# A change to a kernel

A Trainium2 kernel in raw Bass. Each change is traced through the code before it is run; then its result is given, and at the end why.

## The inputs

From the reference program:

~~~python
kernel_name = 'mk_prb_d2_jaxref_r8_cd4c79'
~~~

The reference program's inputs, by name, type and shape:

~~~text
L0_attn_x: float32 [4, 512, 128]
L0_attn_Wq: float32 [512, 128]
L0_attn_Wk: float32 [512, 128]
L0_attn_Wv: float32 [1024, 128]
L0_ffn_gate_w: float32 [128, 8]
L0_ffn_gate_b: float32 [8]
L0_ffn_w1: float32 [8, 128, 512]
L0_ffn_b1: float32 [8, 512]
L0_ffn_w2: float32 [8, 512, 128]
L0_ffn_b2: float32 [8, 128]
L1_attn_Wq: float32 [64, 128]
L1_attn_Wk: float32 [64, 128]
L1_attn_Wphi: float32 [64]
L1_attn_Wy_w: float32 [128, 128]
L1_attn_Wy_b: float32 [128]
L1_attn_We_w: float32 [128, 64]
L1_attn_We_b: float32 [128]
L1_ffn_gate_w: float32 [128, 8]
L1_ffn_gate_b: float32 [8]
L1_ffn_w1: float32 [8, 128, 256]
L1_ffn_b1: float32 [8, 256]
L1_ffn_w2: float32 [8, 128, 256]
L1_ffn_b2: float32 [8, 256]
L1_ffn_wg: float32 [8, 256, 256]
L1_ffn_bg: float32 [8, 256]
L1_ffn_w3: float32 [8, 256, 128]
L1_ffn_b3: float32 [8, 128]
~~~

## The kernel

This version passes the check below. Parts that the changes do not touch are left out, as marked.

~~~python
from contextlib import ExitStack
import math
import concourse.bass as bass
from concourse import mybir
F32 = mybir.dt.float32
BF16 = mybir.dt.bfloat16
F16 = mybir.dt.float16
U32 = mybir.dt.uint32
ALU = mybir.AluOpType
ACT = mybir.ActivationFunctionType
AX = mybir.AxisListType
P = 128
B, N, D = 4, 512, 128
TOK = B * N
NT = TOK // P
TB = N // P
H, R = 8, 64
E = 8
# ... lines 19 to 26 left out
BLK = 64
PAIRS = BLK // 2
QUADS = 4
GROUPS = PAIRS // QUADS
# ... lines 31 to 51 left out
def first_max(dve, chain, values, desc, top, tie, rank, mask):
    chain.link(dve.reduce_max(top, values, axis=AX.X))
    chain.link(dve.tensor_tensor(tie, values, per_tile(top, E), ALU.is_equal))
    chain.link(dve.tensor_tensor(tie, tie, desc, ALU.mult))
    chain.link(dve.reduce_max(rank, tie, axis=AX.X))
    chain.link(dve.tensor_tensor(mask, desc, per_tile(rank, E), ALU.is_equal))
def norm_scale(dve, chain, x, stats, mv, std, rstd, var_ready, std_ready):
# ... lines 59 to 64 left out
    dve.tensor_scalar(std, mv[:, :, 1], LN_EPS, None, ALU.add).then_inc(var_ready, 1)
    dve.wait_ge(std_ready, 1)
    chain.link(dve.reciprocal(rstd, std))
def layers_kernel(nc, x, wqk, wv, gate0_w, gate0_b, w1, b1, w2, b2,
# ... lines 69 to 75 left out
    with ExitStack() as ctx:
        def sb(name, shape, dt=F32):
            return ctx.enter_context(nc.sbuf_tensor(name, shape, dt))
        g.x1 = sb("x1", [P, NT, D])
        g.xnT = sb("xnT", [P, TOK])
        g.ident = sb("ident", [P, P])
        g.share = sb("share", [P, NT, E])
        g.arena = sb("arena", [P, 2 * PAIRS * N])
        g.taken = 0
        def take(*shape, dt=F32):
# ... lines 86 to 88 left out
            assert g.taken <= 2 * PAIRS * N
# ... lines 90 to 93 left out
            elif len(shape) == 3:
                v = v.rearrange("p (a b c) -> p a b c", a=shape[0], b=shape[1])
            return v
        g.disp = nc.dram_tensor("disp", (SLOTS, D), F32, kind="Internal").ap()
        g.eout = nc.dram_tensor("eout", (SLOTS, D), F32, kind="Internal").ap()
        g.x_tiles = x.rearrange("b (t p) d -> p (b t) d", p=P)
        g.out_tiles = out.rearrange("b (t p) d -> p (b t) d", p=P)
        g.xn = take(NT, D)
        g.wqk_sb = take(H, P)
        g.wv_sb = take(H * D)
        g.w1_sb = take(E, F0)
        g.w2_sb = take(E, FT, D)
        g.b1_sb = take(E, FT)
        g.b2_sb = take(E, D)
        g.gathered = take(NT, D)
# ... lines 109 to 130 left out
def normalise_and_route(nc, g):
    with ExitStack() as ctx:
# ... lines 133 to 149 left out
        zeros = sb("zeros", [P, ST * D])
        gw = sb("gw", [P, E])
        psX = ctx.enter_context(nc.psum_tensor("psX", [P, 4, 512], F32))
# ... lines 153 to 163 left out
        def _(sp):
            sp.dma_start(g.x1[:], g.x_tiles).then_inc(x_in, 16)
# ... lines 166 to 179 left out
        def _(pool):
# ... lines 181 to 198 left out
            for t in range(NT):
                pool.indirect_dma_start(
                    g.disp, bass.IndirectOffsetOnAxis(ap=scatter_at[:, t:t + 1], axis=0),
# ... lines 202 to 213 left out
        def _(dve):
            chain = Chain(dve, dve_steps)
            dve.wait_ge(x_in, 16)
            norm_scale(dve, chain, g.x1, g.stats, g.mv, g.std[:], g.rstd[:], var_ready, std_ready)
            for t in range(NT):
                dve.tensor_scalar(g.xn[:, t, :], g.x1[:, t, :], g.mv[:, t, 0:1], g.rstd[:, t:t + 1],
                                  ALU.subtract, ALU.mult).then_inc(xn_ready, 1)
# ... lines 221 to 223 left out
            chain.link(dve.tensor_tensor(g.lg[:], psL[:], g.gateb[:].unsqueeze(1).to_broadcast([P, NT, E]), ALU.add))
# ... lines 225 to 230 left out
            for k in (1, 2, 4, 8):
                chain.link(dve.tensor_copy(pre[:, 1 - at, 0:k], pre[:, at, 0:k]))
                chain.link(dve.tensor_tensor(pre[:, 1 - at, k:NT], pre[:, at, k:NT], pre[:, at, 0:NT - k], ALU.add))
                at = 1 - at
            chain.link(dve.tensor_tensor(queue[:], pre[:, at], psC[:, 1], ALU.subtract))
            chain.link(dve.tensor_tensor(queue[:], queue[:], psC[:, 0], ALU.add))
            chain.link(dve.tensor_tensor(g.tie[:], queue[:], g.mask1[:], ALU.mult))
            chain.link(dve.reduce_sum(own[:], g.tie[:], axis=AX.X))
            chain.link(dve.tensor_scalar(keep[:], own[:], float(CAP), None, ALU.is_le))
            chain.link(dve.tensor_tensor(queue[:], queue[:], place0[:], ALU.add))
            chain.link(dve.tensor_tensor(queue[:], queue[:], g.mask1[:], ALU.mult))
            chain.link(dve.reduce_sum(slot[:], queue[:], axis=AX.X))
            chain.link(dve.tensor_tensor(own[:], slot[:], keep[:], ALU.mult))
            dve.tensor_copy(g.gather_at[:], own[:]).then_inc(places, 1)
            chain.link(dve.tensor_tensor(slot[:], slot[:], past[:], ALU.subtract))
            chain.link(dve.tensor_tensor(slot[:], slot[:], keep[:], ALU.mult))
            chain.link(dve.tensor_tensor(slot[:], slot[:], past[:], ALU.add))
# ... lines 248 to 251 left out
            chain.link(dve.tensor_tensor(g.coef[:], esum[:], keep[:], ALU.mult))
# ... lines 253 to 271 left out
def first_layer(nc, g, take):
    STEPS = H * TB
    with ExitStack() as ctx:
# ... lines 275 to 277 left out
        V = take(TB, H * D)
# ... lines 279 to 282 left out
        rows = take(ST, D)
        rowsT = take(SLOTS)
        hT = take(2, FT, CAP)
        eo = take(E, D)
# ... lines 287 to 291 left out
        ps = ctx.enter_context(nc.psum_tensor("ps0", [P, 8, 512], F32))
# ... lines 293 to 302 left out
        oT_kept, o_done, o_added = sem("oT_kept"), sem("o_done"), sem("o_added")
# ... lines 304 to 311 left out
        def _(pool):
# ... lines 313 to 316 left out
            for t in range(NT):
                pool.indirect_dma_start(
                    g.gathered[:, t, :], None, g.eout,
                    bass.IndirectOffsetOnAxis(ap=g.gather_at[:, t:t + 1], axis=0)).then_inc(gathered_in, 16)
            pool.wait_ge(gathered_in, 16 * NT)
        @block.scalar
        def _(act):
# ... lines 324 to 333 left out
            with act.Fori(0, B) as b:
# ... lines 335 to 340 left out
                def exp_step(s):
# ... lines 342 to 344 left out
                    act.activation(ex[:, s % 3, :], ps[:, SB[s % 3], :], ACT.Exp, bias=nmax[:, s % 4:s % 4 + 1],
                                   accum_out=den[:, s % 4:s % 4 + 1]).then_inc(exp_ready, 1)
# ... lines 347 to 361 left out
        def _(dve):
            for e in range(E):
                dve.wait_ge(eo_done, e + 1)
                dve.tensor_copy(eo[0:CAP, e, :], ps[0:CAP, 4 + e % 2, 0:D]).then_inc(eo_kept, 1)
            dve.sem_inc(o_added, 1)
            with dve.Fori(0, B) as b:
                dve.wait_ge(o_done, b + 1)
                dve.tensor_copy(xTb, g.xnT[:, bass.ds(b * N, N)]).then_inc(row_staged, 1)
# ... lines 370 to 381 left out
                def norm_step(s):
# ... lines 383 to 385 left out
                    dve.tensor_scalar(ex[:, s % 3, :], ex[:, s % 3, :], rden[:, s % 4:s % 4 + 1], None,
                                      ALU.mult).then_inc(p_ready, 1)
# ... lines 388 to 397 left out
                dve.wait_ge(o_done, b + 2)
                xr = g.x1[:, bass.ds(b * TB, TB), :]
                dve.tensor_tensor(xr, xr, ps[:, TBK[0], :].rearrange("p (t d) -> p t d", t=TB),
                                  ALU.add).then_inc(o_added, 1)
        @block.tensor
        def _(pe):
# ... lines 404 to 416 left out
            def down(e):
# ... lines 418 to 420 left out
                pe.matmul(ps[0:CAP, 4 + e % 2, 0:D], one_row[0:1, 0:CAP], g.b2_sb[0:1, e, :], start=True, stop=False)
                for f in range(FT):
                    ins = pe.matmul(ps[0:CAP, 4 + e % 2, 0:D], hT[:, e % 2, f, :], g.w2_sb[:, e, f, :],
# ... lines 424 to 432 left out
            pe.sem_inc(o_done, 1)
            with pe.Fori(0, B) as b:
# ... lines 435 to 445 left out
                def scores(s):
                    h, t = s // TB, s % TB
                    if t == 0:
                        pe.wait_ge(qk_kept, b * 2 * H + 2 * (h + 1))
                    if s >= 3:
                        pe.wait_ge(exp_ready, b * STEPS + s - 2)
                    pe.matmul(ps[:, SB[s % 3], :], qT[:, h % 2, t * P:(t + 1) * P], kT[:, h % 2, :],
                              start=True, stop=True).then_inc(s_done, 1)
# ... lines 454 to 461 left out
                def weigh(h):
                    pe.wait_ge(pT_kept, b * STEPS + (h + 1) * TB)
                    for m in range(TB):
                        ins = pe.matmul(ps[:, AV, :], V[:, m, h * D:(h + 1) * D], pT[:, h % 2, m, :],
# ... lines 466 to 469 left out
                for s in range(STEPS):
                    scores(s)
# ... lines 472 to 483 left out
                ins.then_inc(o_done, 1)
def second_route(nc, g, take):
    with ExitStack() as ctx:
# ... lines 487 to 490 left out
        xn = take(NT, D)
        shareT = take(TOK)
        gw = take(E)
        b3 = take(D)
# ... lines 495 to 498 left out
        psX = ctx.enter_context(nc.psum_tensor("psX1", [P, 4, 512], F32))
# ... lines 500 to 525 left out
        def _(dve):
            chain = Chain(dve, r_steps)
            for t in range(NT):
                chain.step(dve.scalar_tensor_tensor(g.x1[:, t, :], g.gathered[:, t, :], g.coef[:, t:t + 1],
                                                    g.x1[:, t, :], ALU.mult, ALU.add))
            chain.done()
            norm_scale(dve, chain, g.x1, g.stats, g.mv, g.std[:], g.rstd[:], var_ready, std_ready)
            for t in range(NT):
                dve.tensor_scalar(xn[:, t, :], g.x1[:, t, :], g.mv[:, t, 0:1], g.rstd[:, t:t + 1],
                                  ALU.subtract, ALU.mult).then_inc(xn_ready, 1)
            dve.wait_ge(logits_done, 1)
            chain.link(dve.tensor_tensor(g.lg[:], psL[:], g.gateb[:].unsqueeze(1).to_broadcast([P, NT, E]), ALU.add))
            first_max(dve, chain, g.lg[:], g.desc[:], g.top[:], g.tie[:], g.rank[:], g.mask1[:])
            chain.link(dve.scalar_tensor_tensor(g.lg[:], g.mask1[:], -1e30, g.lg[:], ALU.mult, ALU.add))
# ... lines 540 to 542 left out
            chain.link(dve.tensor_scalar(p1, p2, 1.0, None, ALU.add))
            chain.link(dve.reciprocal(p1, p1))
            chain.link(dve.tensor_tensor(p2, p2, p1, ALU.mult))
            chain.link(dve.tensor_tensor(term, g.mask1[:], per_tile(p1, E), ALU.mult))
            chain.link(dve.tensor_tensor(g.mask2[:], g.mask2[:], per_tile(p2, E), ALU.mult))
            dve.tensor_tensor(g.share[:], term, g.mask2[:], ALU.add).then_inc(share_ready, 1)
            for c in range(4):
                dve.wait_ge(b3_done, c + 1)
                xr = g.x1[:, c * TB:(c + 1) * TB, :]
                dve.tensor_tensor(xr, xr, psX[:, c, :].rearrange("p (t d) -> p t d", t=TB), ALU.add).then_inc(b3_added, 1)
        @block.tensor
        def _(pe):
# ... lines 555 to 566 left out
            for t in range(NT):
                ins = pe.transpose(psX[0:E, t // TB, (t % TB) * P:(t % TB + 1) * P], g.share[:, t, :], g.ident[:])
# ... lines 569 to 575 left out
def second_layer(nc, g, sb):
    x1, xnT, ident = g.x1, g.xnT, g.ident
    share = g.share[:].rearrange("p t e -> p (t e)")
    MB = TOK // BLK
    BB = N // BLK
    ON_ACT = [1, 1, 1, 1, 1, 1, 1, 1]
    ON_DVE = [QUADS - n for n in ON_ACT]
    BANKS = 3
    DV = D + 1
    with ExitStack() as ctx:
        def sem(name):
            return ctx.enter_context(nc.semaphore(name))
        feat = g.arena[:].rearrange("p (s k n) -> p s k n", s=2, k=PAIRS)
        kT = sb("kT2", [P, TOK])
        q2 = sb("q2", [P, TOK // 2])
        V = sb("V2", [P, NT, DV])
        phi_cols = sb("phi_cols", [P, GROUPS, 32])
        sel = sb("sel", [P, GROUPS, QUADS, P], F16)
        weT = sb("weT", [P, DV])
        bias_out = sb("bias_out", [P, D])
# ... lines 596 to 604 left out
        sums = sb("sums", [P, 2, GROUPS, QUADS])
        sumsT = sb("sumsT", [P, 2, P])
# ... lines 607 to 611 left out
        w3 = sb("w3e", [P, GT * D])
# ... lines 613 to 615 left out
        ps = ctx.enter_context(nc.psum_tensor("ps2", [P, 8, 512], F32))
        psS, psB = ps[:, 0, :], ps[:, 2:5, :]
        psT = psO = ps[:, 5, :]
        psX, psY, psZ = ps[:, 6, :], ps[:, 7, :], ps[:, 1, :]
        wq, wk = feat[:, 1, 0, 0:P], feat[:, 1, 0, P:2 * P]
        wy, wyb = feat[:, 1, 0, 2 * P:3 * P], feat[:, 1, 0, 3 * P:4 * P]
        web, phi = feat[:, 1, 1, 0:D], feat[:, 1, 1, D:D + 1]
        rho = feat[:, 1, 2, 0:P]
        mask_c = feat[:, 1, 3, 0:QUADS]
        w2_in, c2_made, c2_ready, prep = sem("w2_in"), sem("c2_made"), sem("c2_ready"), sem("prep2")
        pq_done, pq_kept = sem("pq_done"), sem("pq_kept")
        feat_ready, act_feat, e_ready = sem("feat_ready"), sem("act_feat"), sem("e_ready")
        s_done, max_ready, shift_ready = sem("s2_done"), sem("max_ready"), sem("shift_ready")
        ex_ready, exh_ready, split_step, spread_ready = sem("ex_ready"), sem("exh_ready"), sem("split_step"), sem("spread_ready")
        bc_done, reduced, placed = sem("bc_done"), sem("reduced"), sem("placed")
        exT_done, exT_kept = sem("exT_done"), sem("exT_kept")
        o_done, fin_steps, fin_ready, out_done = sem("o2_done"), sem("fin_steps"), sem("fin_ready"), sem("out_done")
        w12_in, wg_in, w3_in = sem("w12_in"), sem("wg_in"), sem("w3_in")
        left_done, right_done, left_kept, z_ready = sem("left_done"), sem("right_done"), sem("left_kept"), sem("z_ready")
        gate_done, s_ready, y_done, y_added = sem("gate_done"), sem("s_ready"), sem("y_done"), sem("y_added")
        act_passed, pool_passed = sem("act_passed"), sem("pool_passed")
        with nc.Block() as block:
            @block.sync
            def _(sp):
# ... lines 640 to 645 left out
                sp.dma_start(weT[:, 0:D], g.a_we).then_inc(w2_in, 16)
# ... lines 647 to 650 left out
            def _(pool):
# ... lines 652 to 654 left out
                pool.memset(weT[:, D:DV], 0.0).then_inc(c2_ready, 1)
                pool.memset(V[:, :, D:DV], 1.0).then_inc(c2_ready, 1)
                pool.memset(sumsT[:], 0.0).then_inc(c2_ready, 1)
# ... lines 658 to 662 left out
                for gg in range(GROUPS):
                    for half in range(2):
                        if half:
                            pool.wait_ge(prep, gg + 1)
                        ins = pool.affine_select(out=v[:, gg], in_=v[:, gg], compare_op=ALU.not_equal, fill=1.0,
                                                 base=-2 * gg - 16 * half, pattern=[[-32, QUADS], [-1, 2], [0, A]],
                                                 channel_multiplier=1)
                        ins.then_inc(c2_ready if half else prep, 1)
                pool.affine_select(out=mask_c, in_=mask_c, compare_op=ALU.is_ge, fill=0.0, base=-16,
                                   pattern=[[-32, QUADS]], channel_multiplier=1).then_inc(c2_made, 1)
                pool.wait_ge(c2_made, 3)
                pool.affine_select(out=mask_c, in_=mask_c, compare_op=ALU.is_ge, fill=0.0, base=31,
                                   pattern=[[32, QUADS]], channel_multiplier=-1).then_inc(c2_ready, 1)
            CONSTS = 7 + GROUPS + 1
            @block.vector
            def _(dve):
                dve.wait_ge(w2_in, 10 * 16)
                dve.wait_ge(c2_ready, CONSTS)
                flat = phi_cols[:].rearrange("p g n -> p (g n)")
                for h in range(2):
                    for d in range(2):
                        at = 16 * d + h
                        col = flat[h * A:(h + 1) * A, at:at + 34 * (GROUPS - 1) + 1:34]
                        dve.tensor_copy(col, phi[h * A:(h + 1) * A, :].to_broadcast([A, GROUPS])).then_inc(pq_kept, 1)
                dve.tensor_reduce(split_by[:], mask_c, axis=AX.X, op=ALU.add, negate=True).then_inc(pq_kept, 1)
                n = 0
                for c in range(B):
                    dve.wait_ge(pq_done, 3 * c + 1)
                    qv = ps[:, 0, :].rearrange("p (n h) -> p n h", h=2)
                    for h in range(2):
                        dve.tensor_copy(q2[h * A:(h + 1) * A, c * N // 2:(c + 1) * N // 2],
                                        qv[h * A:(h + 1) * A, :, h]).then_inc(pq_kept, 1)
                    dve.wait_ge(pq_done, 3 * c + 2)
                    dve.tensor_copy(kT[:, c * N:(c + 1) * N], ps[:, 1, :]).then_inc(pq_kept, 1)
                    dve.wait_ge(pq_done, 3 * c + 3)
                    dve.tensor_tensor(V[:, c * TB:(c + 1) * TB, 0:D], ps[:, 2 + c, :].rearrange("p (t d) -> p t d", t=TB),
                                      wyb.unsqueeze(1).to_broadcast([P, TB, D]), ALU.add).then_inc(pq_kept, 1)
                dve.wait_ge(pq_done, 3 * B + 1)
                dve.tensor_tensor(bias_out[:], ps[:, 6, 0:D], web, ALU.add).then_inc(pq_kept, 1)
            @block.tensor
            def _(pe):
                pe.wait_ge(w2_in, 10 * 16)
                pe.wait_ge(c2_ready, CONSTS)
                for c in range(B):
                    if c:
                        pe.wait_ge(pq_kept, 5 + 4 * c)
                    xc = xnT[:, c * N:(c + 1) * N]
                    pe.matmul(ps[:, 0, :], wq, xc, start=True, stop=True).then_inc(pq_done, 1)
                    pe.matmul(ps[:, 1, :], wk, xc, start=True, stop=True).then_inc(pq_done, 1)
                    for i in range(TB):
                        t = c * TB + i
                        ins = pe.matmul(ps[:, 2 + c, i * D:(i + 1) * D], xnT[:, t * P:(t + 1) * P], wy,
                                        start=True, stop=True)
# ... lines 716 to 722 stand in the diff
                return m + 2, j, gg - lag, 2
            return m + 1, 1 - j, gg - lag + GROUPS, 1
        def makes(late, first, last):
            return not last or (late[1] == 1 and late[3] == 1)
        def slot_parts(m):
            return m // BB, m * PAIRS
# ... lines 729 to 737 stand in the diff
                def largest(m, j):
                    dve.wait_ge(s_done, m + 1)
                    dve.reduce_max(nmax[:, j:j + 1], psS, axis=AX.X, negate=True).then_inc(max_ready, 1)
# ... lines 741 to 753 stand in the diff
                    dve.wait_ge(o_done, m + 1)
                    dve.tensor_scalar(den[:, 0:1], psO[:, D:DV], EPS_DEN * 2.0 ** EX_LIFT, None,
                                      ALU.add).then_inc(fin_steps, 1)
                    dve.wait_ge(fin_steps, n0 + 1)
                    dve.reciprocal(den[:, 0:1], den[:, 0:1]).then_inc(fin_steps, 1)
                    dve.wait_ge(fin_steps, n0 + 2)
                    dve.tensor_tensor(den[:, 1:2], den[:, 0:1], psO[:, D:DV], ALU.mult).then_inc(fin_steps, 1)
                    dve.wait_ge(fin_steps, n0 + 3)
                    dve.wait_ge(y_added, (m + 1) * TB)
                    dve.scalar_tensor_tensor(row, bias_out[:], den[:, 1:2], row, ALU.mult, ALU.add).then_inc(fin_steps, 1)
                    dve.wait_ge(fin_steps, n0 + 4)
                    dve.scalar_tensor_tensor(row, psO[:, 0:D], den[:, 0:1], row, ALU.mult, ALU.add).then_inc(fin_ready, 1)
                def product(m, f, first=False):
                    dve.wait_ge(right_done, m * GT + f + 1)
                    dve.wait_ge(left_kept, m * GT + f + 1)
                    if not first:
# ... lines 770 to 813 stand in the diff
                def roots(m, j, gg, before=True):
                    b, pair0 = slot_parts(m)
                    if before:
                        act.wait_ge(reduced, m * PAIRS - 2 * PAIRS + QUADS * (gg + 1))
                    if ON_ACT[gg]:
                        act.sem_inc(act_passed, 1)
                    for c in range(ON_DVE[gg], QUADS):
                        act.activation(feat[:, j, QUADS * gg + c, :], kT[:, bass.ds(b * N, N)], ACT.Relu,
                                       bias=q2[:, bass.ds(pair0 + GROUPS * c + gg, 1)]).then_inc(act_feat, 1)
                    act.wait_ge(feat_ready, m * sum(ON_DVE) + sum(ON_DVE[:gg + 1]))
                    if sum(ON_ACT):
                        act.wait_ge(act_feat, m * sum(ON_ACT) + sum(ON_ACT[:gg + 1]))
                    grp = feat[:, j, QUADS * gg:QUADS * (gg + 1), :].rearrange("p k n -> p (k n)")
                    act.activation(grp, grp, ACT.Sqrt, bias=eps[:]).then_inc(e_ready, 1)
                def exponentials(m, j, before=2):
                    act.wait_ge(shift_ready, m + 1)
                    if before == 2:
                        act.wait_ge(exT_done, m - 1)
                        act.wait_ge(spread_ready, m - 1)
                    act.activation(ex[:, j, :], psS, ACT.Exp, bias=shift[:, j:j + 1]).then_inc(ex_ready, 1)
                    if before:
                        act.wait_ge(split_step, m)
                    act.activation(exh[:], psS, ACT.Exp, bias=shift[:, j:j + 1]).then_inc(exh_ready, 1)
                def keep_exT(m, j, warm=True):
                    act.wait_ge(exT_done, m + 1)
                    if warm:
                        act.wait_ge(o_done, m - 1)
                    act.activation(exT[:, j, :, j * BLK:(j + 1) * BLK].rearrange("p t (c r) -> p t c r", c=QUADS),
                                   psT.rearrange("p (t c r) -> p t c r", t=TB, c=QUADS)[:, :, :, 0:16],
                                   ACT.Copy).then_inc(exT_kept, 1)
                def keep_left(m, f, first=False):
                    act.wait_ge(left_done, m * GT + f + 1)
                    if not first:
                        act.wait_ge(z_ready, m * GT - GT + f + 1)
                    act.sem_inc(act_passed, 1)
                    act.activation(left[:, f, :], psY, ACT.Identity, bias=b1[:, f, bass.ds(m % E, 1)]).then_inc(left_kept, 1)
                def silu(m, first=False):
                    if not first:
                        act.wait_ge(y_done, m)
                    for f in range(GT):
                        act.wait_ge(gate_done, m * GT + f + 1)
                        act.sem_inc(act_passed, 1)
                        act.activation(s[:, f, :], (psZ, psX)[f], ACT.Silu,
                                       bias=bg[:, f, bass.ds(m % E, 1)]).then_inc(s_ready, 1)
                def tile(t, first=False, last=False):
                    for j in range(2):
                        m = t * 2 + j
                        none = first and j == 0
                        for gg in range(GROUPS):
                            if gg == LEFT_AT[0] and not (last and j == 1):
                                keep_left(m + 1, 0)
                            if gg == LEFT_AT[1]:
                                keep_left(m, 1, none)
                            if gg == 1:
                                keep_exT(m, j, warm=not first)
                            if gg == 5 and not (last and j == 1):
                                exponentials(m + 1, 1 - j, before=1 if none else 2)
                            if gg == 5:
                                silu(m, none)
                            late = behind(m, j, gg, FEATURE_LAG)
                            if makes(late, first, last):
                                roots(*late[0:3], before=not (first and late[3] == 1))
                for n in range(2 * GROUPS - FEATURE_LAG):
                    roots(n // GROUPS, n // GROUPS, n % GROUPS, before=False)
                    if n == GROUPS + 3:
                        exponentials(0, 0, before=0)
                keep_left(0, 0, first=True)
                tile(0, first=True)
                with act.Fori(1, NT - 1) as t:
                    tile(t)
                tile(NT - 1, last=True)
            @block.gpsimd
            def _(pool):
                def split(m, j, before=2):
                    pool.wait_ge(exh_ready, m + 1)
                    if before:
                        pool.wait_ge(spread_ready, m)
                    if before == 2:
                        pool.wait_ge(placed, 2 * (m - 1))
                    if before == 2:
                        pool.wait_ge(bc_done, (m - 1) * PAIRS)
                    pool.sem_inc(pool_passed, 1)
                    pool.tensor_scalar(part[:], exh[:], split_by[:], None, ALU.mult).then_inc(split_step, 1)
                    pool.wait_ge(split_step, m + 1)
                    pool.tensor_tensor(spread[:, j, :], part[:], ex[:, j, :], ALU.add).then_inc(spread_ready, 1)
                def place(m, j, last_split, warm=True):
                    pool.wait_ge(reduced, (m + 1) * PAIRS)
                    if warm:
                        pool.wait_ge(o_done, m - 1)
                    v = sumsT[:, j, j * BLK:(j + 1) * BLK].rearrange("p (c g h) -> p g c h", c=QUADS, h=2)
                    for h in range(2):
                        if h:
                            pool.wait_ge(placed, 2 * m + 1)
                        else:
                            pool.wait_ge(spread_ready, last_split)
                        pool.sem_inc(pool_passed, 1)
                        pool.tensor_copy(v[h * A:(h + 1) * A, :, :, h], sums[h * A:(h + 1) * A, j]).then_inc(placed, 1)
                def tile(t, first=False, last=False):
                    for j in range(2):
                        m = t * 2 + j
                        if not (last and j == 1):
                            split(m + 1, 1 - j, before=1 if first and j == 0 else 2)
                        place(m, j, m + 1 if last and j == 1 else m + 2, warm=not first)
                split(0, 0, before=0)
                tile(0, first=True)
                with pool.Fori(1, NT - 1) as t:
                    tile(t)
                tile(NT - 1, last=True)
            @block.tensor
            def _(pe):
                def scores(m, j, gg, first=False):
                    pe.wait_ge(e_ready, m * GROUPS + gg + 1)
                    if gg == 0 and not first:
                        pe.wait_ge(exh_ready, m)
                    for c in range(QUADS):
                        ins = pe.matmul(psS[32 * c:32 * (c + 1), :], phi_cols[:, gg, :],
                                        feat[:, j, QUADS * gg + c, :], start=(gg == 0), stop=(gg == GROUPS - 1))
                    if gg == GROUPS - 1:
                        ins.then_inc(s_done, 1)
                def broadcast(m, j, gg, c, warm=True):
                    k = QUADS * gg + c
                    if warm or k >= BANKS:
                        before = k - BANKS if k >= BANKS else k + PAIRS // BANKS * BANKS - PAIRS
                        before = before - BANKS if before >= 0 and k < BANKS else before
                        pe.wait_ge(reduced, m * PAIRS + before + 1)
                    pe.matmul(psB[:, k % BANKS, :], sel[:, gg, c, :], spread[:, j, :], start=True,
                              stop=True).then_inc(bc_done, 1)
                def transpose_ex(m, j, before=2):
                    pe.wait_ge(ex_ready, m + 1)
                    if before:
                        pe.wait_ge(exT_kept, m)
                    if before == 2:
                        pe.wait_ge(fin_ready, m - 1)
# ... lines 947 to 961 stand in the diff
                        if first < 2:
                            pe.wait_ge(left_kept, m * GT)
                        if first < 1:
                            pe.wait_ge(y_added, (m - 1) * TB)
                    else:
                        pe.wait_ge(left_kept, m * GT + 1)
                    pe.matmul(psY, w1[:, f * P:(f + 1) * P], xnT[:, bass.ds(m // E * N, N)], start=True,
                              stop=True).then_inc(left_done, 1)
                def right_product(m, f, first=0):
                    if f:
                        pe.wait_ge(z_ready, m * GT + 1)
                    elif first < 2:
                        pe.wait_ge(s_ready, m * GT)
                    pe.matmul(psX, w2[:, f * P:(f + 1) * P], xnT[:, bass.ds(m // E * N, N)], start=True,
                              stop=True).then_inc(right_done, 1)
                def gate(m, f, half):
                    if half == 0 and f == 0:
                        pe.wait_ge(z_ready, (m + 1) * GT)
                        pe.wait_ge(wg_in, (m + 1) * 16)
                    ins = pe.matmul((psZ, psX)[f], wg[:, half * DFF + f * P:half * DFF + (f + 1) * P], z[:, half, :],
                                    start=(half == 0), stop=(half == 1))
                    if half:
                        ins.then_inc(gate_done, 1)
                def down(m, half, last=False):
                    if half == 0:
                        pe.wait_ge(s_ready, (m + 1) * GT)
                        pe.wait_ge(w3_in, (m + 1) * 16)
                        if not last:
                            pe.wait_ge(left_kept, (m + 2) * GT)
                    for i in (2 * half, 2 * half + 1):
                        for f in range(GT):
                            ins = pe.matmul(psY[:, i * D:(i + 1) * D], s[:, f, i * P:(i + 1) * P],
                                            w3[:, f * D:(f + 1) * D], start=(f == 0), stop=(f == GT - 1))
                    if half:
                        ins.then_inc(y_done, 1)
                def tile(t, first=False, last=False):
                    for j in range(2):
                        m = t * 2 + j
                        none, final = first and j == 0, last and j == 1
                        work = {
                            (0, 1): lambda: transpose_ex(m, j, before=0 if none else 1 if first else 2),
                            (0, 3): lambda: left_product(m, 1),
                            (2, 0): lambda: right_product(m, 1),
                            (2, 3): lambda: none or down(m - 1, 0),
                            (3, 1): lambda: none or down(m - 1, 1),
                            (3, 3): lambda: gate(m, 0, 0),
# ... lines 1008 to 1015 stand in the diff
                        for gg in range(GROUPS):
                            for c in range(QUADS):
# ... lines 1018 to 1042 stand in the diff
                    sp.dma_start(w1[:], g.e_w1[bass.ds(e, 1), :, :].rearrange("e d f -> (e d) f")).then_inc(w12_in, 16)
                    sp.dma_start(w2[:], g.e_w2[bass.ds(e, 1), :, :].rearrange("e d f -> (e d) f")).then_inc(w12_in, 16)
                def load_gate(e):
                    sp.dma_start(wg[:].rearrange("p (t n) -> p t n", t=GT),
                                 g.e_wg[bass.ds(e, 1), :, :].rearrange("e (t p) n -> p (e t) n", p=P)).then_inc(wg_in, 16)
                def load_down(e):
                    sp.dma_start(w3[:].rearrange("p (t n) -> p t n", t=GT),
                                 g.e_w3[bass.ds(e, 1), :, :].rearrange("e (t p) n -> p (e t) n", p=P)).then_inc(w3_in, 16)
                load_up(0)
                load_gate(0)
                load_down(0)
                with sp.Fori(1, MB) as u:
                    sp.wait_ge(right_done, u * GT)
                    load_up(u % E)
                    sp.wait_ge(gate_done, u * GT)
                    load_gate(u % E)
                    sp.wait_ge(y_done, u)
                    load_down(u % E)
                for b in range(B):
                    sp.wait_ge(fin_ready, (b + 1) * BB)
                    sp.wait_ge(y_added, (b + 1) * BB * TB)
                    sp.dma_start(g.out_tiles[:, b * TB:(b + 1) * TB, :], x1[:, b * TB:(b + 1) * TB, :]).then_inc(out_done, 16)
                sp.wait_ge(out_done, 16 * B)
def _layout(inputs):
    import numpy as np
    def heads(w, width):
        return np.asarray(w).reshape(8, width, 128).transpose(2, 0, 1)
    def columns(b):
        b = np.asarray(b)
        return b.reshape(b.shape[0], -1, 128).transpose(2, 1, 0)
    def twice(w):
        return np.concatenate([w, w], axis=1)
    i = {k: np.asarray(v) for k, v in inputs.items()}
    return {
        "x": i["L0_attn_x"],
        "wqk": np.concatenate([heads(i["L0_attn_Wq"], 64), heads(i["L0_attn_Wk"], 64)], axis=2),
        "wv": i["L0_attn_Wv"].T,
        "gate0_w": i["L0_ffn_gate_w"], "gate0_b": i["L0_ffn_gate_b"],
        "w1": i["L0_ffn_w1"], "b1": columns(i["L0_ffn_b1"]).transpose(0, 2, 1), "w2": i["L0_ffn_w2"], "b2": i["L0_ffn_b2"],
        "a_wq": twice(i["L1_attn_Wq"].T), "a_wk": twice(i["L1_attn_Wk"].T),
        "a_phi": np.concatenate([i["L1_attn_Wphi"], i["L1_attn_Wphi"]]).reshape(128, 1),
        "a_wy": i["L1_attn_Wy_w"].T, "a_wyb": i["L1_attn_Wy_b"],
        "a_we": np.concatenate([i["L1_attn_We_w"].T, i["L1_attn_We_w"].T], axis=0), "a_web": i["L1_attn_We_b"],
        "gate1_w": i["L1_ffn_gate_w"], "gate1_b": i["L1_ffn_gate_b"],
        "e_w1": i["L1_ffn_w1"], "e_b1": columns(i["L1_ffn_b1"]),
        "e_w2": i["L1_ffn_w2"], "e_b2": columns(i["L1_ffn_b2"]),
        "e_wg": i["L1_ffn_wg"], "e_bg": columns(i["L1_ffn_bg"]),
        "e_w3": i["L1_ffn_w3"], "e_b3": i["L1_ffn_b3"],
    }
def kernel(**inputs):
    import numpy as np
    import concourse.bacc as bacc
    from concourse.bass_utils import run_bass_kernel_spmd
    nc = bacc.Bacc("TRN2", target_bir_lowering=False, num_devices=1)
    arrays, args = {}, {}
    for name, a in _layout(inputs).items():
# ... lines 1099 to 1101 left out
    out = nc.dram_tensor("out_0", (B, N, D), F32, kind="ExternalOutput").ap()
# ... lines 1103 to 1105 left out
~~~

## The check

Each version is built for the chip and then run in the instruction-level simulator with its race detector on. The run must end, and the outputs must be finite and agree with the reference within bounds. A version can fail by a data race, a semaphore race, a deadlock, NaN or inf, wrong values, a read of memory that it has not written, or a refusal by the build. The simulator fills memory that was never written with NaN and refuses most reads of bytes that still belong to an earlier tile. The race detector takes semaphore waits and drains, with what follows from them, as order. Queue order serves between TensorE's matmuls and transposes, except in the row-tile case below; on another engine it does not order a compute instruction's write after an earlier compute instruction's read, whatever the distance. It also counts as data races, when nothing orders them, two engines on one PSUM bank and 32-partition quadrant, reads included; two matmuls from different row tiles of one tiling mode into one bank and quadrant; and two Pool instructions in which different Q7 cores both read or both write the same 16 partitions, the cores being counted from each operand's start partition. A wait on an engine's compute instruction covers its earlier compute instructions. Most reads of SBUF or PSUM bytes last written under another tensor's name are refused, padding included.

## Change 1, to the kernel above

~~~diff
--- before.py
+++ after.py
@@ -716,7 +716,7 @@
                     ins.then_inc(pq_done, 1)
                 pe.matmul(ps[:, 6, 0:D], rho[0:A, :], weT[0:A, 0:D], start=True, stop=True).then_inc(pq_done, 1)
         FEATURE_LAG = 1
-        SCORES_AT = {6: (0, 1, 2), 7: (3,), 0: (4,), 1: (5,), 2: (6,), 3: (7,)}
+        SCORES_AT = {(6, 0): 0, (6, 2): 1, (7, 0): 2, (7, 2): 3, (0, 2): 4, (1, 2): 5, (2, 2): 6, (3, 2): 7}
         Z_AT, LEFT_AT = (1, 2), (7, 1)
         def behind(m, j, gg, lag):
             if gg >= lag:
@@ -729,9 +729,9 @@
         with nc.Block() as block:
             @block.vector
             def _(dve):
-                def features(m, j, gg):
-                    b, pair0 = slot_parts(m)
-                    for c in range(ON_DVE[gg]):
+                def feature(m, j, gg, c):
+                    if c < ON_DVE[gg]:
+                        b, pair0 = slot_parts(m)
                         dve.tensor_scalar(feat[:, j, QUADS * gg + c, :], kT[:, bass.ds(b * N, N)],
                                           q2[:, bass.ds(pair0 + GROUPS * c + gg, 1)], 0.0,
                                           ALU.add, ALU.max).then_inc(feat_ready, 1)
@@ -741,13 +741,12 @@
                     dve.wait_ge(max_ready, m + 1)
                     dve.tensor_scalar(shift[:, j:j + 1], nmax[:, j:j + 1], EX_LIFT * math.log(2.0), None,
                                       ALU.add).then_inc(shift_ready, 1)
-                def reduce_pairs(m, j, gg):
-                    for c in range(QUADS):
-                        k = QUADS * gg + c
-                        dve.wait_ge(bc_done, m * PAIRS + k + 1)
-                        dve.scalar_tensor_tensor(feat[:, j, k, :], feat[:, j, k, :], 1.0, psB[:, k % BANKS, :],
-                                                 ALU.mult, ALU.mult,
-                                                 accum_out=sums[:, j, gg, c:c + 1]).then_inc(reduced, 1)
+                def reduce_pair(m, j, gg, c):
+                    k = QUADS * gg + c
+                    dve.wait_ge(bc_done, m * PAIRS + k + 1)
+                    dve.scalar_tensor_tensor(feat[:, j, k, :], feat[:, j, k, :], 1.0, psB[:, k % BANKS, :],
+                                             ALU.mult, ALU.mult,
+                                             accum_out=sums[:, j, gg, c:c + 1]).then_inc(reduced, 1)
                 def finish(m, first=False):
                     n0 = m * 4
                     row = x1[:, bass.ds(m // 2, 1), :].rearrange("p t d -> p (t d)")
@@ -770,44 +769,51 @@
                         dve.wait_ge(gate_done, m * GT)
                     dve.scalar_tensor_tensor(z[:, f, :], psX, b2[:, f, bass.ds(m % E, 1)], left[:, f, :],
                                              ALU.add, ALU.mult).then_inc(z_ready, 1)
-                def add_experts(m, first=False):
-                    dve.wait_ge(y_done, m + 1)
-                    if not first:
+                def add_experts(m, i, first=False):
+                    if i == 0:
+                        dve.wait_ge(y_done, m + 1)
+                    if i == 0 and not first:
                         dve.wait_ge(y_added, m * TB)
                         dve.wait_ge(fin_ready, m)
-                    for i in range(TB):
-                        row = x1[:, bass.ds(m // E * TB + i, 1), :].rearrange("p t d -> p (t d)")
-                        dve.scalar_tensor_tensor(row, psY[:, i * D:(i + 1) * D],
-                                                 share[:, bass.ds(m // E * (TB * E) + i * E + m % E, 1)], row,
-                                                 ALU.mult, ALU.add).then_inc(y_added, 1)
+                    row = x1[:, bass.ds(m // E * TB + i, 1), :].rearrange("p t d -> p (t d)")
+                    dve.scalar_tensor_tensor(row, psY[:, i * D:(i + 1) * D],
+                                             share[:, bass.ds(m // E * (TB * E) + i * E + m % E, 1)], row,
+                                             ALU.mult, ALU.add).then_inc(y_added, 1)
                 def tile(t, first=False, last=False):
                     for j in range(2):
                         m = t * 2 + j
-                        none = first and j == 0
+                        none, final = first and j == 0, last and j == 1
+                        work = {
+                            (1, 3): lambda: product(m, 0, none),
+                            (2, 3): lambda: product(m, 1, none),
+                            (4, 0): lambda: none or add_experts(m - 1, 0, first),
+                            (4, 3): lambda: final or largest(m + 1, 1 - j),
+                            (5, 0): lambda: none or add_experts(m - 1, 1),
+                            (5, 2): lambda: none or add_experts(m - 1, 2),
+                            (5, 3): lambda: none or add_experts(m - 1, 3),
+                            (7, 3): lambda: none or finish(m - 1),
+                        }
                         for gg in range(GROUPS):
-                            reduce_pairs(m, j, gg)
-                            if gg == Z_AT[0] or gg == Z_AT[1]:
-                                product(m, gg - Z_AT[0], none)
                             late = behind(m, j, gg, FEATURE_LAG)
-                            if makes(late, first, last):
-                                if not (first and late[3] == 1):
-                                    dve.wait_ge(reduced, (late[0] - 2) * PAIRS + QUADS * (late[2] + 1))
-                                features(*late[0:3])
-                            if gg == 4 and not none:
-                                add_experts(m - 1, first)
-                            if gg == 4 and not (last and j == 1):
-                                largest(m + 1, 1 - j)
-                            if gg == 6 and not none:
-                                finish(m - 1)
+                            for c in range(QUADS):
+                                reduce_pair(m, j, gg, c)
+                                if makes(late, first, last):
+                                    if c == 0 and not (first and late[3] == 1):
+                                        dve.wait_ge(reduced, (late[0] - 2) * PAIRS + QUADS * (late[2] + 1))
+                                    feature(*late[0:3], c)
+                                if (gg, c) in work:
+                                    work[gg, c]()
                 for n in range(2 * GROUPS - FEATURE_LAG):
-                    features(n // GROUPS, n // GROUPS, n % GROUPS)
+                    for c in range(QUADS):
+                        feature(n // GROUPS, n // GROUPS, n % GROUPS, c)
                     if n == GROUPS + 3:
                         largest(0, 0)
                 tile(0, first=True)
                 with dve.Fori(1, NT - 1) as t:
                     tile(t)
                 tile(NT - 1, last=True)
-                add_experts(MB - 1)
+                for i in range(TB):
+                    add_experts(MB - 1, i)
                 finish(MB - 1)
             @block.scalar
             def _(act):
@@ -947,15 +953,17 @@
                     for i in range(TB):
                         ins = pe.transpose(psT[:, i * P:(i + 1) * P], ex[:, j, i * P:(i + 1) * P], ident[:])
                     ins.then_inc(exT_done, 1)
-                def combine(m, j, last=False):
+                def combine(m, j, half, last=False):
                     b = m // BB
-                    pe.wait_ge(placed, 2 * (m + 1))
-                    pe.wait_ge(exT_kept, m + 1 if last else m + 2)
-                    for i in range(TB):
+                    if half == 0:
+                        pe.wait_ge(placed, 2 * (m + 1))
+                        pe.wait_ge(exT_kept, m + 1 if last else m + 2)
+                    for i in (2 * half, 2 * half + 1):
                         pe.matmul(psO[:, 0:DV], exT[:, j, i, :],
                                   V[:, bass.ds(b * TB + i, 1), :].rearrange("p t d -> p (t d)"),
                                   start=(i == 0), stop=False)
-                    pe.matmul(psO[:, 0:DV], sumsT[:, j, :], weT[:], start=False, stop=True).then_inc(o_done, 1)
+                    if half:
+                        pe.matmul(psO[:, 0:DV], sumsT[:, j, :], weT[:], start=False, stop=True).then_inc(o_done, 1)
                 def left_product(m, f, first=0):
                     if f == 0:
                         pe.wait_ge(w12_in, (m + 1) * 32)
@@ -1008,8 +1016,9 @@
                             (4, 1): lambda: gate(m, 0, 1),
                             (4, 3): lambda: gate(m, 1, 0),
                             (5, 1): lambda: gate(m, 1, 1),
-                            (5, 3): lambda: none or combine(m - 1, 1 - j),
-                            (6, 1): lambda: final or left_product(m + 1, 0, first=1 if none else 0),
+                            (5, 3): lambda: none or combine(m - 1, 1 - j, 0),
+                            (6, 1): lambda: none or combine(m - 1, 1 - j, 1),
+                            (6, 3): lambda: final or left_product(m + 1, 0, first=1 if none else 0),
                             (7, 1): lambda: final or right_product(m + 1, 0),
                         }
                         pe.wait_ge(spread_ready, m + 1)
@@ -1018,25 +1027,27 @@
                                 broadcast(m, j, gg, c, warm=not none)
                                 if (gg, c) in work:
                                     work[gg, c]()
-                                if c == 2:
-                                    for k in SCORES_AT.get(gg, ()):
-                                        if gg >= 6 and not last:
-                                            scores(m + 2, j, k)
-                                        elif gg < 6 and not final:
-                                            scores(m + 1, 1 - j, k)
+                                if (gg, c) in SCORES_AT:
+                                    k = SCORES_AT[gg, c]
+                                    if gg >= 6 and not last:
+                                        scores(m + 2, j, k)
+                                    elif gg < 6 and not final:
+                                        scores(m + 1, 1 - j, k)
                 for gg in range(GROUPS):
                     scores(0, 0, gg, first=True)
                 left_product(0, 0, first=2)
                 right_product(0, 0, first=2)
-                for gg in SCORES_AT[6] + SCORES_AT[7]:
-                    scores(1, 1, gg)
+                for (gg, c), k in SCORES_AT.items():
+                    if gg >= 6:
+                        scores(1, 1, k)
                 tile(0, first=True)
                 with pe.Fori(1, NT - 1) as t:
                     tile(t)
                 tile(NT - 1, last=True)
                 down(MB - 1, 0, last=True)
                 down(MB - 1, 1)
-                combine(MB - 1, 1, last=True)
+                combine(MB - 1, 1, 0, last=True)
+                combine(MB - 1, 1, 1)
             @block.sync
             def _(sp):
                 def load_up(e):
~~~

### Trace

1. Hunks in order.
 - `SCORES_AT`: keys become (gg, c). Groups 0 and 2 move to (6,0) and (7,0); 1 and 3 stay at (6,2) and (7,2), and 4-7 stay at c = 2 of gg 0-3. Bank psS (0), e_ready, exh_ready.
 - `features` → `feature(m, j, gg, c)`, one column of feat; feat_ready.
 - `reduce_pairs` → `reduce_pair`, one pair; bc_done, reduced, sums, psB banks 2-4.
 - `add_experts` takes i, with its waits only at i == 0; psY, x1, y_added.
 - DVE `tile`: reduce and feature alternate per c; product, add_experts, largest and finish sit in a `work` dict. Prologue and tail are split likewise.
 - `combine` is halved, psO bank 5, at (5,3) and (6,1); left_product(m+1, 0) moves to (6,3).
 - PE loop and prologue follow the new SCORES_AT; the tail calls both combine halves.

2. Scores. Block m runs groups 4-7 of m+1 at gg 0-3, then 0-3 of m+2 at gg 6-7, so each block's groups run 0..7 and start/stop stay paired. The prologue gives 0, 1, 2, 3 for block 1. At t = 15, gg >= 6 is skipped by `not last`, and m = 30 still does scores(31, 4-7). Does psS at (6,0) get overwritten under a reader? `pe.wait_ge(exh_ready, m)` with argument m+2 needs the exponentials of block m+1, which waited for shift_ready from largest. Could that wait hang PE? exponentials(m+1) needs largest at DVE (4,3), which needs bc_done for k = 19 and s_done from PE (3,2), both before (6,0). Its split_step comes from split(m), one pool trip earlier. No cycle.

3. combine. Between (5,3) and (6,1) PE writes bank 0 (scores) and banks 2-4 (broadcasts), never bank 5, so the psO group keeps its bits; start only at i == 0. Half 0's `exT_kept >= m + 2` holds back the overwrite of psT in the same bank. finish(m-1) at (7,3) waits o_done m, given at (6,1). transpose_ex(m+1) at (0,1) waits fin_ready m; PE's broadcasts k = 0, 1 need reduced up to pair 31, which DVE gives just before finish. It runs on.

4. left_product(m+1, 0) at (6,3) waits y_added >= m*4. The fourth add of block m-1 is at DVE (5,3), which needs only bc_done for k = 23. keep_left(m+1, 0) is at ACT gg 7, product(m+1, 0) at (1,3) of the next block. No cycle.

5. add_experts and finish on x1. At m = 5: add_experts(4, 0) waits y_done 5, y_added 16, fin_ready 4; finish(3) ran at (7,3) of block 4. i = 1..3 follow those waits on the same engine. finish(4) waits y_added 20. Its den and row accesses come after the wait fin_ready 4. Tail: i == 0 waits y_added 124 and fin_ready 31, then finish(31) waits 128. These close.

6. DVE's own writes to feat. Block m, gg >= 1: feature(m+2, j, gg-1, c) overwrites column 4(gg-1)+c; at c == 0 `dve.wait_ge(reduced, ...)` gives m*32 + 4*gg, the whole group. At gg = 0 it gives m*32. The wait is skipped for `first and late[3] == 1`. For m = 0 that is feature(1, 1, 7), fresh columns. For m = 1 it is feature(2, 0, 7, c), over columns 28-30 of half 0, which block 0 reduced. Is that ordered? reduce_pair(1, 1, 0, 0) waits bc_done 33, and broadcast(1, k = 0) waited reduced >= 32 - 2 + 1 = 31, which covers pair 28. For c = 1, bc_done 34 followed reduced >= 32. Closed for DVE by the broadcast's wait.

7. The same skip exists on ACT: `roots(*late[0:3], before=not (first and late[3] == 1))`. At m = 1, gg = 0, late = behind(1, 1, 0, 1) = (2, 0, 7, 1), so before is False. With ON_DVE[7] = 3, ACT writes c = 3: `act.activation(feat[:, j, QUADS * gg + c, :], ...)`, feat[:, 0, 31, :]. Its previous user is reduce_pair(0, 0, 7, 3) on DVE, which reads and writes feat[:, 0, 31, :]. What orders ACT after it?

8. ACT's most recent waits are from block 0, gg = 7: keep_left(1, 0) waits left_done 3 (PE at (6,3)) and z_ready 1; roots(2, 0, 6) waits reduced >= 64 - 64 + 28 = 28 and feat_ready >= 2*24 + 21 = 69. act_feat is ACT's own. In block 1, gg = 0, nothing is placed before roots: keep_exT and keep_left are at gg 1, and the column write precedes the feat_ready wait inside roots.

9. Which instruction gives feat_ready 69? Prologue n = 0..14 gives 45, block 0 gg 0 gives 48, and gg 1..7 give 21 more: 69 is feature(2, 0, 6, 2). In the old order it came after reduce_pairs(0, 0, 7), pairs 28-31, so the wait covered pair 31. In the new order it is issued at (7,2), after reduce_pair k = 30 and before reduce_pair k = 31 at (7,3). The wait now covers pairs up to 30 only. The ordering that the skipped `reduced` wait relied upon is gone.

10. Any other path? Earlier gg 5 waits (shift_ready 2, split_step 1, gate_done 2) are all older than pair 31. PE's later broadcasts wait on reduced, but ACT waits on no PE event after left_done 3. Pool's place(0), which does wait reduced 32, is not waited for by ACT here. So the ACT write of feat[:, 0, 31, :] and the DVE reduce of pair 31 are unordered. Later tiles have before=True and wait reduced 32*(m'-2) + 32, so only this trip is open.

11. Remaining places. Lambdas are called within the iteration that made them, so m and j are right. product keeps its places at the ends of gg 1 and 2. Operands, engines and shapes are unchanged, with no new buffer. largest at (4,3) overwrites nmax after s_done, which follows exh_ready and so the earlier reads.

12. Weighing: no deadlock and no build fault turned up. One dependency is lost in tile 0, j = 1, gg = 0: ACT's Relu into column 31 against DVE's read and write of it from block 0. No semaphore chain orders them on any schedule, so the race detector should report a data race; wrong values would need the timing to go badly and would come later.

Verdict before the run: it fails with a data race (chance of passing: 5 in 100).

### Result

The version failed with a data race.

~~~text
RaceCondition: Single-core race (core 0)
READ(arena) without proper synchronization with prior op WRITE(arena) which is Activation instruction #392, but this READ is only synchronized with Activation instructions through #384.
Prior Instruction I-3671 : ACT Activation out=[dt.float32@arena_set+15872:[[32768, 128], [1, 512]]] in=[dt.float32@kT2_set:[[2048, 128], [1, 512]], dt.float32@q2_set+95:[[1024, 128], [1, 1]], 1, 0] func=ActivationFunctionType.Relu  update:S[act_feat]++1
Current Instruction I-2272 : DVE TensorScalarPtr wait:S[bc_done]>=32 out=[dt.float32@arena_set+15872:[[32768, 128], [1, 512]], dt.float32@sums_set+31:[[64, 128], [1, 1]]] in=[dt.float32@arena_set+15872:[[32768, 128], [1, 512]], 1, dt.float32@ps2_set+1536:[[4096, 128], [1, 512]]] op0=AluOpType.mult reverse0=False op1=AluOpType.mult reverse1=False apply_transpose=False is_tensor_scalar_addr=False is_scalar_tensor_tensor=True is_tensor_tensor_scan=False negate_second_output=False  update:S[reduced]++1
~~~

## Trying a fix

Steps 7 to 10 already found this fault. Prior I-3671 is ACT's Relu from roots(2, 0, 7): arena offset 15872 is column 31, q2 offset 95 is 64 + 24 + 7. Current I-2272, waiting on bc_done 32, is DVE's reduce_pair(0, 0, 7, 3).

~~~diff
--- before.py
+++ after.py
@@ -879,5 +879,5 @@
                             late = behind(m, j, gg, FEATURE_LAG)
                             if makes(late, first, last):
-                                roots(*late[0:3], before=not (first and late[3] == 1))
+                                roots(*late[0:3], before=not (none and late[3] == 1))
                 for n in range(2 * GROUPS - FEATURE_LAG):
                     roots(n // GROUPS, n // GROUPS, n % GROUPS, before=False)
~~~

At m = 1, gg = 0, roots(2, 0, 7) now waits reduced 64 - 64 + 32 = 32, so pair 31 is finished before column 31 is rewritten. Block 0 still skips the wait. DVE reaches pair 31 without needing this activation, so no cycle appears. DVE's own skipped wait stays: bc_done 33 already follows reduced 31, which covers pairs 28 to 30. The remaining risk is a second race, hidden by this one, among the regrouped calls. Chance of passing: 90 in 100.

The patched version failed with a data race.

~~~text
PsumBankConflict: PSUM bank conflict (core 0): PE WRITE(ps2) and the earlier DVE READ(ps2) both use PSUM bank 5, partitions 0-31, and nothing orders them: the earlier instruction is DVE instruction #2860 and engine PE is only synchronized with DVE instructions through #2857. Two engines may not access one 2048-byte PSUM bank within the same 32-partition quadrant at the same time, reads included and whether or not their bytes overlap (here partitions 0-127 on DVE and 0-127 on PE): the bank is one single-ported RAM per partition and the hardware does not arbitrate. On trn2 the NEFF runs to completion and NRT reports TRAINIUM_NC_ERROR_TYPE_PSUM_COLLISION (NRT_EXEC_COMPLETED_WITH_ERR, code 1004), a colliding read can return corrupted data and a colliding Activation or DVE write is mostly dropped; measured for every pairing of a PE write, an Activation read or write and a DVE read or write in one block, clean across quadrants and across banks. Order the two with a semaphore wait, or put them on different banks. (neuron-cc's scheduler fences such pairs, in a pass concourse does not run; Ti
~~~

### A second try, on top of the first

The first fault is gone; another that it hid now shows. DVE read #2860 and a later PE write share bank 5, which is psO and psT, and PE has DVE only through #2857; the message is cut after "Ti". In block 31, finish(30) now stands at (7,3), behind reduce_pair k = 31. The tail's combine(31, 1, 0, last=True) waits placed 64, hence reduced 1024, and exT_kept 32. That covers the last pair but not finish(30), which reads psO in three instructions right after it. The old finish at gg == 6 preceded pair 31. The (7, 3) line set it off. Inside the loop transpose_ex(m) waits fin_ready m - 1 before combine(m - 1), so only the tail is open. It needs fin_ready 31; waiting there keeps finish in its new place.

~~~diff
--- before.py
+++ after.py
@@ -959,4 +959,6 @@
                         pe.wait_ge(placed, 2 * (m + 1))
                         pe.wait_ge(exT_kept, m + 1 if last else m + 2)
+                        if last:
+                            pe.wait_ge(fin_ready, m)
                     for i in (2 * half, 2 * half + 1):
                         pe.matmul(psO[:, 0:DV], exT[:, j, i, :],
~~~

With m = 31 the tail waits fin_ready 31, so finish(30)'s last psO read ends before start=True writes the bank. That finish needs o_done 31, given at PE (6,1), and y_added 124, given at DVE (5,3), so no cycle arises. finish(31) increments only after o_done 32, which follows this wait. The tail's down is covered: broadcast 31 waited for pair 28, behind the last add. Another hidden ordering loss is possible but was not found. Chance of passing: 91 in 100.

The patched version passed the check.

The run confirms both waits together; the first hunk alone did not pass, the second was not run alone, and the patched version was not run on a chip. The patch cures both faults: ACT's `reduced` wait, skipped before the change too, is now made for one call in the first tile, and PE's `fin_ready` wait applies to the tail's first half. The tail combine can no longer overlap finish(30), and every part of the change stays. The printed code shows no other place to mend.

## Why change 1 failed

The Trainium skill's overview page gives the rule: engines run independently and only semaphores order them. A wait between two compute instructions that is skipped in the first tile is sound only where there is no earlier use to wait for, or while another wait, an explicit drain or, between TensorE's matmuls and transposes, queue order covers that use; before the change ACT's wait on `feat_ready` did so.

The second fault has the same root: the tail leaned on `placed` to cover finish. On a chip ACT could overwrite the column before DVE reads it, so harm is possible; not run.

The trace in hindsight. Steps 7 to 10 decided the first fault and hold.

Step 4 is false in "needs only bc_done for k = 23": the fourth add also stands behind `add_experts(m - 1, 0)`, which waits `y_done` m, `y_added` and `fin_ready`.

Step 11 is false in "product keeps its places": in the old order `product` stood before the `features` of its gg, and now it stands after them. This does not bear on either fault.

Step 12 is false in "One dependency is lost": there are two, as the run of the first try showed. Step 3 checked `combine` and `finish` only in the loop, not the tail call. The patched version orders both.

To carry over. When work on one engine is interleaved more finely or moved later, recount, for each access that leans on a wait placed for other work, which earlier instruction that semaphore value still covers; waits skipped in the first tile and calls in the tail are places to look.
